# A change to a kernel

A Trainium2 kernel in raw Bass. Each change is traced through the code before it is run; then its result is given, and at the end why.

## The inputs

From the reference program:

~~~python
kernel_name = 'mk_gnn_ffn_d2_gnn_r8_97b356'
~~~

The reference program's inputs, by name, type and shape:

~~~text
x: float32 [12500, 256]
src: int32 [212500]
dst: int32 [212500]
edge_weight: float32 [212500]
L0_gnn_W1: float32 [256, 256]
L0_gnn_W2: float32 [256, 256]
L0_ffn_gamma: float32 [256]
L0_ffn_beta: float32 [256]
L0_ffn_Wr: float32 [256, 8]
L0_ffn_br: float32 [8]
L0_ffn_W1: float32 [8, 256, 512]
L0_ffn_b1: float32 [8, 512]
L0_ffn_W2: float32 [8, 512, 256]
L0_ffn_b2: float32 [8, 256]
L1_gnn_Wp: float32 [128, 256]
L1_gnn_bp: float32 [128]
L1_gnn_W1: float32 [256, 128]
L1_gnn_b1: float32 [256]
L1_gnn_W2: float32 [256, 128]
L1_gnn_b2: float32 [256]
L1_ffn_attention_mask: float32 [8, 1, 1, 512]
L1_ffn_wr: float32 [256, 1]
L1_ffn_br: float32 [1]
L1_ffn_w1: float32 [256, 1024]
L1_ffn_b1: float32 [1024]
L1_ffn_w2: float32 [1024, 256]
L1_ffn_b2: float32 [256]
~~~

## The kernel

This version passes the check below. Parts that the changes do not touch are left out, as marked.

~~~python
import numpy as np
import concourse.bass as bass
from concourse import mybir
from contextlib import ExitStack
# ... lines 5 to 10 stand in the diff
P = 128
N = 12500
E = 212500
D = 256
NB = -(-N // P)
# ... lines 16 to 22 stand in the diff
PJ = 128
H1 = 1024
HT1 = H1 // P
# ... lines 26 to 33 stand in the diff
C_GAMMA = C_B1 + NE * HT0
C_BETA = C_GAMMA + KD
# ... lines 36 to 39 left out
NCOL = C_WR1 + KD
# ... lines 41 to 46 left out
class At:
    def __init__(self, i, c):
        self.i, self.c = i, c
    def __sub__(self, d):
        return At(self.i, self.c - d)
    def __add__(self, d):
        return At(self.i, self.c + d)
    @property
    def par(self):
        return self.c % 2
    def times(self, m, add=0):
        if self.i is None:
            return self.c * m + add
        return self.i * (2 * m) + (self.c * m + add)
    def uses(self, m, add=0):
        if self.i is None:
            return (self.c // 2 + 1) * m + add
        return self.i * m + ((self.c // 2 + 1) * m + add)
def after(eng, sem, at, m=1, add=0):
    if at.i is not None:
        assert at.c * m + m + add > 0
    if at.c * m + m + add > 0:
        eng.wait_ge(sem, at.times(m, m + add))
def landed(eng, sems, at, m=16):
    assert at.i is None or at.c >= 0
    if at.c >= 0:
        eng.wait_ge(sems[at.par], at.uses(m))
def gnn_kernel(nc, xpad, edges, firsts, dstrun, wmoe1, wmoe2, gw0, wp, gw1, wf1, wf2, b2e, cols, rows, out):
    ctx = ExitStack()
    with ctx:
        def sb(name, shape, dt=f32):
            return ctx.enter_context(nc.sbuf_tensor(name, shape, dt))
        def sem(name):
# ... lines 80 to 109 stand in the diff
        wgt_t = sb("wgt_t", [P, NB + 1, WROWS])
# ... lines 111 to 126 stand in the diff
        wp_s = sb("wp_s", [P, KD, PJ])
# ... lines 128 to 130 left out
        b2e_s = sb("b2e_s", [NE, D])
        col = sb("col", [P, NCOL])
# ... lines 133 to 138 left out
        xnT = [sb(f"xnT{q}", [P, KD, P]) for q in range(2)]
        hs = [sb(f"hs{q}", [P, HT0, P]) for q in range(2)]
        acc = [sb(f"acc{q}", [P, D]) for q in range(2)]
# ... lines 142 to 145 left out
        rs = sb("rs", [P, 2, CH])
        inv = sb("inv", [P, 2, CH])
        mvc = [sb(f"mvc{q}", [P, CH, 2]) for q in range(2)]
        sm = sb("sm", [P, 8])
# ... lines 150 to 156 left out
        eq = sb("eq", [P, NE, NE])
        rank = sb("rank", [P, NE])
# ... lines 159 to 165 stand in the diff
        brow = sb("brow", [1, D])
# ... lines 167 to 176 left out
        k_cols = sb("k_cols", [P, 3], i32)
        k_f = sb("k_f", [P, 8])
        k_ix = sb("k_ix", [P, 1], i32)
# ... lines 180 to 185 stand in the diff
        first_f = sb("first_f", [P, CC])
        thr_i = sb("thr_i", [P, NB + 1], i32)
# ... lines 188 to 192 left out
        g_in = [sem(f"gathered{j}") for j in range(WROWS)]
        go_sp, go_gp, go_v, go_t = sem("go_sp"), sem("go_gp"), sem("go_v"), sem("go_t")
        s_dst, s_flag, s_flagp, s_zero = sem("dsts_in"), sem("flag_steps"), sem("flag_sum"), sem("zeros")
        k_zeroed, k_in, k_gather, k_v, k_sum, k_scatter = (sem("general_" + n) for n in ("zeroed", "edges_in", "gathered", "vector", "summed", "scattered"))
        k_low_ready = sem("general_low")
        s_rest = [pair("rest_in_l0_"), pair("rest_in_l1_")]
        s_par, s_first, s_w2 = sem("params"), sem("first_edges"), sem("moe_weights")
# ... lines 200 to 206 stand in the diff
        s_x0, s_bst, s_r, s_xn = (sem(n) for n in ("x0_ready", "b_stat_steps", "b_scale", "xn_ready"))
        s_iv, s_di = sem("b_inverse"), sem("d_inverse")
        s_xnTp, s_xnT, s_lgp, s_lg, s_rt, s_dl, s_ex, s_exs, s_wf = (
# ... lines 210 to 212 left out
        s_hps, s_h, s_y, s_acc = sem("hidden_sum"), sem("hidden_ready"), sem("y_sum"), sem("acc_ready")
# ... lines 214 to 218 left out
        u_idx, u_eq, u_oh, u_sum, u_sq, u_sqTp, u_sqT, u_gnn, u_x2, u_bst3, u_r, u_xn, u_base, u_xnTp, u_xnT, u_wp, u_wc, u_wts, u_hps, u_h, u_y, u_yw = (
            sem("l1_" + n) for n in ("idx", "eq", "onehot", "summed", "sqrt", "sqrt_T", "sqrtT_ready", "gnn", "x2_ready", "stat_steps", "scale",
                                     "xn_ready", "base_ready", "xn_T", "xnT_ready", "w_sum", "w_col", "w_kept", "hidden_sum", "hidden_ready", "y_sum", "yw_ready"))
# ... lines 222 to 229 stand in the diff
        LOOP0 = (NB - FRONT0) // 2
        def drive(eng, body, nsteps):
# ... lines 232 to 236 left out
            for s in range(FRONT0 + 2 * LOOP0, nsteps):
                body(At(None, s))
        def has(at, d):
# ... lines 240 to 245 stand in the diff
            return eng.value_load(flag_i[0:1, 0:1], min_val=0, max_val=1)
        def load_rest(sp, flag, layer, b):
# ... lines 248 to 254 left out
        def _(sp):
# ... lines 256 to 265 left out
            for dst, src in ((col[:, :], cols), (row[:, :], rows[0:1, :].broadcast_to([P, NROW])),
                             (wp_s[:, :, :], wp.rearrange("(k p) n -> p k n", p=P)),
# ... lines 268 to 288 stand in the diff
            def general(layer):
                width = (D, PJ)[layer]
# ... lines 291 to 378 left out
        def _(gp):
            gp.iota(iota_i[:, :], [[1, P]], base=0, channel_multiplier=0).then_inc(s_iota, 1)
            gp.iota(part_i[:, :], [[0, 1]], base=0, channel_multiplier=1).then_inc(s_iota, 1)
            gp.iota(thr_i[:, :], [[P, NB + 1]], base=0, channel_multiplier=0).then_inc(s_iota, 1)
            gp.iota(tri_i[:, :, :], [[-1, NE], [1, NE]], base=0, channel_multiplier=0).then_inc(s_iota, 1)
# ... lines 384 to 390 stand in the diff
            def general(layer):
                table = (t_xn, t_hp)[layer]
                width = (D, PJ)[layer]
                with gp.If(flag == 1):
                    gp.wait_ge(k_zeroed, 16 * (NB + 1) * (layer + 1))
# ... lines 396 to 402 stand in the diff
                                              compute_op=ALU.add).then_inc(k_scatter, 16)
                        gp.wait_ge(k_scatter, r * 16 + 16 * (ER * layer + 1))
# ... lines 405 to 408 left out
            def body(at):
# ... lines 410 to 413 left out
                for j in range(WROWS):
                    if j == WROWS - 1 and (at.i is not None or at.c + 1 < NB):
                        after(gp, s_sum, b - 1, WROWS)
# ... lines 417 to 423 stand in the diff
                gp.wait_ge(s_hpst[q], 16 * (NB // 2))
# ... lines 425 to 440 left out
        def _(v):
# ... lines 442 to 447 left out
            v.tensor_copy(part_f[:, :], part_i[:, :]).then_inc(s_const, 1)
            v.tensor_copy(thr_f[:, :], thr_i[:, :]).then_inc(s_const, 1)
# ... lines 450 to 455 stand in the diff
            cmp = oh[0][:, 0:11, :].rearrange("p j n -> p (j n)")[:, 0:(NB + 1) * CC].rearrange("p (b c) -> p b c", c=CC)
            v.tensor_tensor(cmp, first_f[:, :].unsqueeze(1).broadcast_to([P, NB + 1, CC]),
# ... lines 458 to 479 left out
            def chunk_stats(n):
                q = n.par
                landed(v, p_ld, n)
                for t in range(CH):
                    v.bn_stats(st[:, t, :], xin[q][:, t, :]).then_inc(p_bn, 1)
                after(v, p_bn, n, CH)
                v.sem_inc(go_v)
                for t in range(CH):
                    v.bn_aggr(mvc[q][:, t, :], st[:, t, :]).then_inc(p_mv, 1)
                after(v, p_mv, n, CH)
                v.tensor_scalar(rs[:, q, :], mvc[q][:, :, 1], EPS, None, ALU.add).then_inc(p_ve, 1)
                after(v, p_ve, n)
                after(v, p_rs, n - 2)
                v.reciprocal(inv[:, q, :], rs[:, q, :]).then_inc(p_iv, 1)
# ... lines 494 to 542 stand in the diff
            def general(layer):
                width = (D, PJ)[layer]
                dst_f, before, ok, here, off, to, dump, wone = (k_f[:, k:k + 1] for k in range(8))
                with v.If(flag == 1):
# ... lines 547 to 549 left out
                    with v.Fori(0, ER) as r:
                        v.wait_ge(k_in, r * 64 + 64 * (ER * layer + 1))
                        n = [0]
                        def link(ins):
                            n[0] += 1
                            ins.then_inc(k_v, 1)
                            v.wait_ge(k_v, r * KV + (KV * ER * layer + n[0]))
# ... lines 557 to 563 left out
                        link(v.tensor_scalar(to, off, here, dump, ALU.mult, ALU.add))
                        link(v.tensor_copy(k_ix[:, :], to))
# ... lines 566 to 578 stand in the diff
                N1 = at.i is not None or at.c + 1 < NB
# ... lines 580 to 615 left out
                if Dd:
                    after(v, s_dr, d)
                    after(v, s_dTp, d - 1)
                    v.tensor_scalar(xnd, acc[d.par][:, :], mvd[:, 0:1], rd[:, 0:1], ALU.subtract, ALU.mult).then_inc(s_dn, 1)
                if B:
# ... lines 621 to 626 stand in the diff
                    if e < 0:
                        landed(v, s_x1st, c - 2)
# ... lines 629 to 645 stand in the diff
                    lj = lg[:, :].unsqueeze(1).broadcast_to([P, NE, NE])
                    le = lg[:, :].unsqueeze(2).broadcast_to([P, NE, NE])
# ... lines 648 to 656 left out
                    after(v, s_rt, b, 8, -6)
# ... lines 658 to 663 stand in the diff
                    v.tensor_tensor(hq, hT[d.par][:, :], hT[d.par][:, :], ALU.mult).then_inc(s_hq, 1)
                if B:
# ... lines 666 to 671 left out
                    v.reciprocal(sm[:, 6:7], sm[:, 5:6]).then_inc(s_rt, 1)
# ... lines 673 to 684 stand in the diff
            v.tensor_tensor(brow[:, :], row[0:1, R_GB1:R_GB1 + D], row[0:1, R_GB2:R_GB2 + D], ALU.add).then_inc(s_brow, 1)
            def onehot1(b, g):
# ... lines 687 to 698 stand in the diff
            general(1)
# ... lines 700 to 749 left out
            def link(ins):
                nf[0] += 1
# ... lines 752 to 758 stand in the diff
            bits = cmpf.bitcast(i32)
# ... lines 760 to 771 left out
            def search(key, base, bits_, star):
                link(v.memset(cand, base + 2.0 ** (bits_ - 1)))
                link(v.memset(step, 2.0 ** (bits_ - 1)))
                n0 = done[0]
# ... lines 776 to 787 stand in the diff
            def wanted_less_above(key, star):
                v.tensor_scalar(cmpf, key, star, 0.0, ALU.is_gt, ALU.add, accum_out=count).then_inc(f_cnt, 1)
# ... lines 790 to 817 left out
        def _(a):
            def chunk_scale(n):
# ... lines 820 to 831 stand in the diff
                def gelu(e):
                    k = e % 2
# ... lines 834 to 842 stand in the diff
                    a.copy(xaT[:, :, :], ps[2][:, :].rearrange("p (k n) -> p k n", k=2 * KD)).then_inc(s_aggT, 1)
# ... lines 844 to 847 left out
                if B:
                    after(a, s_iv, b)
                    after(a, s_xn, b - 1)
                    a.activation(rb[:, :], sm[:, 7:8], ACT.Sqrt).then_inc(s_r, 1)
                if C:
# ... lines 853 to 872 stand in the diff
                    landed(a, s_htst, d - 2)
# ... lines 874 to 893 left out
            def body1(at):
# ... lines 895 to 911 left out
                if B:
                    after(a, u_xnTp, b)
                    after(a, u_hps, b - 2, 2)
                    a.copy(xnT[b.par][:, :, :], ps[2][:, 0:D].rearrange("p (k n) -> p k n", k=KD)).then_inc(u_xnT, 1)
# ... lines 916 to 939 stand in the diff
                with t.If(flag == 1):
# ... lines 941 to 950 stand in the diff
                def sums(g):
                    if g == 0:
# ... lines 953 to 982 stand in the diff
                if B:
                    after(t, s_xnT, b - 1, KD)
# ... lines 985 to 991 stand in the diff
                    last.then_inc(s_T, 1)
                if A:
                    sums(1)
                if B:
# ... lines 996 to 1000 left out
                    last.then_inc(s_gnn, 1)
                if C:
# ... lines 1003 to 1011 stand in the diff
                    for k in range(KD):
                        last = t.transpose(ps[2][:, k * P:(k + 1) * P], xn[:, k * P:(k + 1) * P], ident[:, :])
                    last.then_inc(s_xnTp, 1)
                if Dd:
# ... lines 1016 to 1018 left out
                    for k in range(KD):
# ... lines 1020 to 1028 stand in the diff
                    for k in range(KD):
                        last = t.matmul(ps[4][:, D:D + NE], xnT[b.par][:, k, :], col[:, C_WR0 + k * NE:C_WR0 + (k + 1) * NE],
                                        start=(k == 0), stop=(k == KD - 1))
                    last.then_inc(s_lgp, 1)
                if Dd:
# ... lines 1034 to 1037 left out
                    for k in range(KD):
                        last = t.matmul(ps[1 - at.par][:, D:D + P], wp_s[:, k, :], xndT[:, k, :], start=(k == 0), stop=(k == KD - 1))
# ... lines 1040 to 1056 stand in the diff
            t.wait_ge(s_brow, 1)
            general(1)
            def body1(at):
                A, B, C = has(at, 0), has(at, 1), has(at, 2)
                b, c = at - 1, at - 2
                def sums(g):
# ... lines 1063 to 1069 stand in the diff
                    sums(0)
# ... lines 1071 to 1139 left out
        gw0=np.concatenate([a(L0_gnn_W1).T, a(L0_gnn_W2).T], 1), wp=a(L1_gnn_Wp).T,
# ... lines 1141 to 1149 left out
~~~

## The check

Each version is built for the chip and then run in the instruction-level simulator with its race detector on. The run must end, and the outputs must be finite and agree with the reference within bounds. A version can fail by a data race, a semaphore race, a deadlock, NaN or inf, wrong values, a read of memory that it has not written, or a refusal by the build. The simulator fills memory that was never written with NaN and refuses most reads of bytes that still belong to an earlier tile.

## Change 1, to the kernel above

~~~diff
--- before.py
+++ after.py
@@ -5,6 +5,7 @@
 f32 = mybir.dt.float32
 i32 = mybir.dt.int32
 bf16 = mybir.dt.bfloat16
+f16 = mybir.dt.float16
 ALU = mybir.AluOpType
 ACT = mybir.ActivationFunctionType
 AX = mybir.AxisListType
@@ -16,7 +17,7 @@
 TAIL = N - (NB - 1) * P
 CC = 13
 ER = P * CC
-WROWS = 20
+WROWS = 19
 KD = D // P
 NE, H0 = 8, 512
 HT0 = H0 // P
@@ -26,8 +27,11 @@
 KEEP = int(0.5 * N) - 1
 EPS = 1e-5
 GRP = 2
-GW = WROWS // GRP
+GROUP = [range(0, WROWS // 2 + 1), range(WROWS // 2 + 1, WROWS)]
 GT = 5
+BANKS = [(k, range(j, min(j + GT, WROWS))) for k in range(3) for j in range(0, WROWS, GT)]
+WCH = 8
+WSZ = 2 * NE * 2 * P * H0 // P // WCH
 CH = 7
 NCH = NB // CH
 C_B1 = 0
@@ -80,30 +84,48 @@
             return ctx.enter_context(nc.semaphore(name))
         def pair(name):
             return [sem(name + "0"), sem(name + "1")]
-        t_xn = nc.dram_tensor("t_xn", [NB * P, D], f32).ap()
+        t_xn = nc.dram_tensor("t_xn", [NB * P, 2 * D], f16).ap()
         t_x1 = nc.dram_tensor("t_x1", [NB * P, D], f32).ap()
         t_ht = nc.dram_tensor("t_ht", [NB * P, PJ], f32).ap()
         t_hp = nc.dram_tensor("t_hp", [NB * P, PJ], f32).ap()
         t_base = nc.dram_tensor("t_base", [NB * P, D], f32).ap()
         ARENA = NB * D
         arena = sb("arena", [P, ARENA])
+        gap = 2 * WSZ
+        def raw(c):
+            return arena[:, c * WSZ:(c + 1) * WSZ]
+        def part(c, low):
+            return arena[:, gap + c * WSZ:gap + (c + 1) * WSZ].bitcast(f16)[:, low * WSZ:(low + 1) * WSZ]
         w1e = arena[:, 0:NE * KD * H0].rearrange("p (e k h) -> p e k h", e=NE, k=KD)
         w2e = arena[:, NE * KD * H0:NE * (KD * H0 + HT0 * D)].rearrange("p (e t d) -> p e t d", e=NE, t=HT0)
-        at0 = NE * (KD * H0 + HT0 * D)
-        win = arena[0:NB, at0:at0 + WROWS * 3 * P].bitcast(i32).rearrange("p (j k) -> p j k", j=WROWS)
+        w1s = [[part(e // 2, low)[:, e % 2 * KD * H0:(e % 2 + 1) * KD * H0].rearrange("p (k h) -> p k h", k=KD) for low in range(2)]
+               for e in range(NE)]
+        w2s = [[part(WCH // 2 + e // 2, low)[:, e % 2 * HT0 * D:(e % 2 + 1) * HT0 * D].rearrange("p (t d) -> p t d", t=HT0) for low in range(2)]
+               for e in range(NE)]
+        at_win = 2 * WSZ
+        win = arena[0:NB, at_win:at_win + WROWS * 3 * P].bitcast(i32).rearrange("p (j k) -> p j k", j=WROWS)
+        at_wf = at_win + WROWS * 3 * P
+        winf = [arena[0:NB, at_wf + k * WROWS * P:at_wf + (k + 1) * WROWS * P].rearrange("p (j k) -> p j k", j=WROWS) for k in range(2)]
+        at0 = gap + WCH * WSZ
+        xs = [[arena[:, (2 * q + low) * P:(2 * q + low + 1) * P].bitcast(f16).rearrange("p (k n) -> p k n", k=KD) for low in range(2)]
+              for q in range(2)]
+        hp16 = [[arena[:, 4 * P + (2 * q + low) * D:4 * P + (2 * q + low + 1) * D].bitcast(f16).rearrange("p (t n) -> p t n", t=HT0)
+                 for low in range(2)] for q in range(2)]
         spot = [at0]
         def l0(*shape):
             size = int(np.prod(shape))
             spot[0] += size
+            assert spot[0] <= ARENA
             flat = arena[:, spot[0] - size:spot[0]]
             if len(shape) == 1:
                 return flat
             return flat.rearrange("p (a b) -> p a b", a=shape[0])
         gw0_s = l0(KD, 2 * D)
-        xnb = [l0(D), l0(D)]
+        xnb = [l0(D).bitcast(f16), l0(D).bitcast(f16)]
         xnd = l0(D)
         xndT = l0(KD, P)
         hq = l0(P)
+        fch = [l0(CH * D), arena[:, at0 - CH * D:at0]]
         yw = arena
         src_t = sb("src_t", [P, NB + 1, WROWS], i32)
         dst_t = sb("dst_t", [P, NB + 1, WROWS], bf16)
@@ -111,16 +133,21 @@
         gbuf = sb("gbuf", [P, WROWS, D])
         oh = [sb(f"oh{q}", [P, WROWS, P]) for q in range(2)]
         gflat = gbuf[:, :, :].rearrange("p j d -> p (j d)")
+        gb16 = gflat.bitcast(f16).rearrange("p (j d) -> p j d", j=WROWS)
+        oh16 = [oh[0][:, :, :].rearrange("p j n -> p (j n)").bitcast(f16)[:, q * WROWS * P:(q + 1) * WROWS * P].rearrange("p (j n) -> p j n", j=WROWS)
+                for q in range(2)]
         xin = [gflat[:, q * CH * D:(q + 1) * CH * D].rearrange("p (t d) -> p t d", t=CH) for q in range(2)]
-        xno = [oh[q][:, 0:CH * D // P, :].rearrange("p j n -> p (j n)").rearrange("p (t d) -> p t d", t=CH)
+        xno = [oh[q][:, 0:CH * D // P, :].rearrange("p j n -> p (j n)").bitcast(f16).rearrange("p (t d) -> p t d", t=CH)
                for q in range(2)]
-        winf = gflat[0:NB, 0:WROWS * P].rearrange("p (j k) -> p j k", j=WROWS)
+        fch = [f.rearrange("p (t d) -> p t d", t=CH) for f in fch]
         idx = sb("idx", [P, 2, WROWS], i32)
         iota_f = sb("iota_f", [P, P])
         iota_i = sb("iota_i", [P, P], i32)
         part_i = sb("part_i", [P, 1], i32)
         part_f = sb("part_f", [P, 1])
         ident = sb("ident", [P, P])
+        ident16 = sb("ident16", [P, P], f16)
+        iota_b = sb("iota_b", [P, P], bf16)
         ones = sb("ones", [P, P])
         tri_i = sb("tri_i", [P, NE, NE], i32)
         tri = sb("tri", [P, NE, NE])
@@ -159,7 +186,16 @@
         ex = sb("ex", [P, NE])
         exs = sb("exs", [P, NE])
         wf = [sb(f"wf{q}", [P, NE]) for q in range(2)]
+        wfs = [sb(f"wfs{q}", [P, NE]) for q in range(2)]
         wfT = sb("wfT", [NE, P])
+        sq = sb("sq", [P, 5])
+        nrm = sb("nrm", [P, 5])
+        bnd = sb("bnd", [P, 4])
+        bnd_i = sb("bnd_i", [P, 4], i32)
+        scl_i = sb("scl_i", [P, 4], i32)
+        scl = scl_i[:, :].bitcast(f32)
+        prod = sb("prod", [P, 2])
+        unscl = sb("unscl", [P, 2])
         wts = sb("wts", [P, NB + 1])
         ps = [ctx.enter_context(nc.psum_tensor(f"ps{b}", [P, 512], f32)) for b in range(8)]
         wc = sb("wc", [P, 2])
@@ -180,6 +216,7 @@
         k_row, k_same, k_low, k_wgt = (oh[0][:, k, :] for k in range(4))
         k_row = k_row.bitcast(i32)
         k_got, k_out = gbuf[:, 0, :], gbuf[:, 1, :]
+        k_got16, k_wgt16 = k_got.bitcast(f16), k_wgt.bitcast(f16)[:, 0:P]
         t_rest = [nc.dram_tensor("t_rest0", [(NB + 1) * P, D], f32).ap(), nc.dram_tensor("t_rest1", [(NB + 1) * P, PJ], f32).ap()]
         rest = [[l0(D), l0(D)], [gbuf[:, q, PJ:2 * PJ] for q in range(2)]]
         first_i = sb("first_i", [P, CC], i32)
@@ -200,7 +237,9 @@
         s_iota, s_const, s_cnt, s_cntp, s_row = (sem(n) for n in ("iotas", "consts", "counted", "count_sum", "rows_of_windows"))
         s_win, s_winf, s_tp, s_tab = (sem(n) for n in ("windows", "windows_f", "window_T", "tables"))
         p_ld, p_st, p_bn, p_mv, p_rs, p_ve, p_xn = pair("p_load"), pair("p_store"), sem("p_bn"), sem("p_mv"), sem("p_rs"), sem("p_var_eps"), sem("p_xn")
-        p_iv = sem("p_inverse")
+        p_iv, p_hi, p_lo = sem("p_inverse"), sem("p_high"), sem("p_low")
+        s_sq, s_sqp, s_nrm, s_scl, s_whi, s_wlo = (sem(n) for n in ("squares", "squares_sum", "norms", "scales", "weights_high", "weights_low"))
+        s_xh, s_xl, s_hh, s_hl = sem("x_high"), sem("x_low"), sem("hidden_high"), sem("hidden_low")
         s_idx, s_oh, s_sum = sem("idx_ready"), sem("onehot_ready"), sem("window_summed")
         s_xb = pair("block_in")
         s_agg, s_T, s_aggT, s_gnn = sem("agg_ready"), sem("aggxn_T"), sem("aggT_ready"), sem("gnn_done")
@@ -222,8 +261,8 @@
         u_agg = sem("l1_agg_ready")
         u_iv = sem("l1_inverse")
         f_ld, f_st = pair("base_in"), pair("out_stored")
-        f_key, f_cnt, f_tot, f_g, f_step, f_c, f_set, f_mask, f_out, s_brow = (
-            sem("f_" + n) for n in ("keys", "count", "total", "grow", "halve", "cand", "set_up", "mask", "out_ready", "bias_row"))
+        f_key, f_cnt, f_tot, f_step, f_out, s_brow = (
+            sem("f_" + n) for n in ("keys", "count", "total", "step", "out_ready", "bias_row"))
         S0 = NB + 3
         S1 = NB + 2
         FRONT0 = 6
@@ -240,6 +279,7 @@
             if at.i is not None:
                 return True
             return 0 <= at.c - d < NB
+        MIDDLE = NCH // 2
         KV = 11
         def flagged(eng):
             eng.wait_ge(s_flag, 7)
@@ -268,21 +308,18 @@
                              (gw1_s[:, :, :], gw1.rearrange("(k p) n -> p k n", p=P)),
                              (wf1_s[:, :, :], wf1.rearrange("(k p) n -> p k n", p=P)),
                              (wf2_s[:, :, :], wf2.rearrange("(k p) n -> p k n", p=P)),
-                             (b2e_s[:, :], b2e)):
+                             (b2e_s[:, :], b2e), (gw0_s, gw0.rearrange("(k p) n -> p k n", p=P))):
                 sp.dma_start(dst, src).then_inc(s_par, 16)
             with sp.Fori(0, NCH // 2 - 1) as i:
                 for q in range(2):
                     n = At(i, 2 + q)
                     after(sp, p_xn, n - 2, CH)
                     load_x(n)
+                    after(sp, p_lo, n - 2)
                     store_xn(n - 2)
             for n in (At(None, NCH - 2), At(None, NCH - 1)):
-                after(sp, p_xn, n, CH)
+                after(sp, p_lo, n)
                 store_xn(n)
-            sp.wait_ge(s_tab, 3 * WROWS // GT)
-            sp.dma_start(gw0_s, gw0.rearrange("(k p) n -> p k n", p=P)).then_inc(s_par, 16)
-            sp.dma_start(w1e, wmoe1.rearrange("e (k p) h -> p e k h", p=P)).then_inc(s_w2, 16)
-            sp.dma_start(w2e, wmoe2.rearrange("e (t p) d -> p e t d", p=P)).then_inc(s_w2, 16)
             for q in range(2):
                 sp.wait_ge(p_st[q], 16 * (NCH // 2))
             flag = flagged(sp)
@@ -384,7 +421,7 @@
             gp.wait_ge(s_row, 3)
             for j in range(WROWS):
                 gp.indirect_dma_start(win[:, j, :], None, edges, bass.IndirectOffsetOnAxis(ap=rowi[:, j:j + 1], axis=0)).then_inc(s_win, 16)
-            gp.wait_ge(s_tab, 3 * WROWS // GT)
+            gp.wait_ge(s_tab, len(BANKS))
             for q in range(2):
                 gp.wait_ge(p_st[q], 16 * (NCH // 2))
             flag = flagged(gp)
@@ -396,7 +433,7 @@
                     with gp.Fori(0, ER) as r:
                         gp.wait_ge(k_in, r * 64 + 64 * (ER * layer + 1))
                         gp.sem_inc(go_gp)
-                        gp.indirect_dma_start(k_got[:, 0:width], None, table, bass.IndirectOffsetOnAxis(ap=k_cols[:, 0:1], axis=0)).then_inc(k_gather, 16)
+                        gp.indirect_dma_start((k_got16, k_got[:, 0:width])[layer], None, table, bass.IndirectOffsetOnAxis(ap=k_cols[:, 0:1], axis=0)).then_inc(k_gather, 16)
                         gp.wait_ge(k_v, r * KV + KV * (ER * layer + 1))
                         gp.sem_inc(go_gp)
                         gp.indirect_dma_start(t_rest[layer], bass.IndirectOffsetOnAxis(ap=k_ix[:, 0:1], axis=0), k_out[:, 0:width], None,
@@ -417,7 +454,7 @@
                         gp.tensor_copy(idx[:, 1 - q, :], src_t[:, bass.ds((b + 1).times(1), 1), :].rearrange("p a j -> p (a j)")).then_inc(s_idx, 1)
                     after(gp, s_sum, b - 1, WROWS, j + 1 - WROWS)
                     gp.sem_inc(go_gp)
-                    gp.indirect_dma_start(gbuf[:, j, :], None, t_xn, bass.IndirectOffsetOnAxis(ap=idx[:, q, j:j + 1], axis=0)).then_inc(g_in[j], 16)
+                    gp.indirect_dma_start(gb16[:, j, :], None, t_xn, bass.IndirectOffsetOnAxis(ap=idx[:, q, j:j + 1], axis=0)).then_inc(g_in[j], 16)
             drive(gp, body, S0)
             gp.wait_ge(s_idx, NB + 1)
             for q in range(2):
@@ -450,6 +487,8 @@
             v.tensor_scalar(tri[:, :, :], tri_i[:, :, :], 0.0, None, ALU.is_lt).then_inc(s_const, 1)
             v.wait_ge(s_const, 8)
             v.tensor_scalar(ident[:, :], iota_f[:, :], part_f[:, 0:1], None, ALU.is_equal).then_inc(s_const, 1)
+            v.tensor_scalar(ident16[:, :], iota_f[:, :], part_f[:, 0:1], None, ALU.is_equal).then_inc(s_const, 1)
+            v.tensor_copy(iota_b[:, :], iota_f[:, :]).then_inc(s_const, 1)
             v.wait_ge(s_first, 16)
             v.tensor_copy(first_f[:, :], first_i[:, :]).then_inc(s_cnt, 1)
             v.wait_ge(s_cnt, 1)
@@ -494,49 +533,55 @@
             def chunk_norm(n):
                 q = n.par
                 after(v, p_rs, n)
-                landed(v, p_st, n - 2)
+                after(v, p_lo, n - 2)
                 for t in range(CH):
-                    v.tensor_scalar(xno[q][:, t, :], xin[q][:, t, :], mvc[q][:, t, 0:1], rs[:, q, t:t + 1], ALU.subtract, ALU.mult).then_inc(p_xn, 1)
+                    v.tensor_scalar(fch[q][:, t, :], xin[q][:, t, :], mvc[q][:, t, 0:1], rs[:, q, t:t + 1], ALU.subtract, ALU.mult).then_inc(p_xn, 1)
+            def chunk_low(n):
+                after(v, p_hi, n)
+                v.tensor_tensor(xno[n.par][:, :, D:2 * D], fch[n.par], xno[n.par][:, :, 0:D], ALU.subtract).then_inc(p_lo, 1)
+            def chunk_step(n):
+                chunk_stats(n + 1)
+                chunk_low(n)
+                chunk_norm(n + 1)
             chunk_stats(At(None, 0))
-            chunk_stats(At(None, 1))
             chunk_norm(At(None, 0))
-            chunk_norm(At(None, 1))
-            chunk_stats(At(None, 2))
-            with v.Fori(0, NCH // 2 - 2) as i:
+            for n in range(3):
+                chunk_step(At(None, n))
+            with v.Fori(0, (MIDDLE - 3) // 2) as i:
                 for q in range(2):
-                    chunk_stats(At(i, 3 + q))
-                    chunk_norm(At(i, 2 + q))
-            chunk_stats(At(None, NCH - 1))
-            chunk_norm(At(None, NCH - 2))
-            chunk_norm(At(None, NCH - 1))
+                    chunk_step(At(i, 3 + q))
             v.wait_ge(s_win, 16 * WROWS)
-            for q in range(2):
-                v.wait_ge(p_st[q], 16 * (NCH // 2))
             blk0 = sm[0:NB, 0:1]
             v.tensor_scalar(blk0, part_f[0:NB, 0:1], float(P), None, ALU.mult).then_inc(s_winf, 1)
             v.wait_ge(s_winf, 1)
-            v.tensor_scalar(oh[0][0:NB, :, :], win[:, :, P:2 * P], blk0, None, ALU.subtract).then_inc(s_winf, 1)
-            v.tensor_copy(winf, win[:, :, 0:P]).then_inc(s_winf, 1)
-            v.tensor_copy(oh[1][0:NB, :, :], win[:, :, 2 * P:3 * P].bitcast(f32)).then_inc(s_winf, 1)
-            for g in range(3 * WROWS // GT):
-                k, j0 = g // (WROWS // GT), g % (WROWS // GT) * GT
+            v.tensor_scalar(winf[0], win[:, :, P:2 * P], blk0, None, ALU.subtract).then_inc(s_winf, 1)
+            v.tensor_copy(winf[1], win[:, :, 0:P]).then_inc(s_winf, 1)
+            for g, (k, js) in enumerate(BANKS):
                 v.wait_ge(s_tp, g + 1)
                 dst = (dst_t, src_t, wgt_t)[k]
-                to, of = dst[:, 0:NB, j0:j0 + GT].rearrange("p b j -> p j b"), ps[g % 8][:, 0:GT * NB].rearrange("p (j b) -> p j b", j=GT)
+                to = dst[:, 0:NB, js[0]:js[-1] + 1].rearrange("p b j -> p j b")
+                of = ps[g % 8][:, 0:len(js) * NB].rearrange("p (j b) -> p j b", j=len(js))
                 if k == 0:
                     v.tensor_scalar(to, of, away[:, 0:1], None, ALU.subtract).then_inc(s_tab, 1)
                 else:
                     v.tensor_copy(to, of).then_inc(s_tab, 1)
+            with v.Fori(0, (NCH - 1 - MIDDLE) // 2) as i:
+                for q in range(2):
+                    chunk_step(At(i, MIDDLE + q))
+            chunk_low(At(None, NCH - 1))
             v.wait_ge(s_par, 16 * 8)
             def onehot(b, g):
                 q = b.par
                 if g == 0:
                     after(v, s_sum, b - 2, WROWS)
-                d = dst_t[:, bass.ds(b.times(1), 1), g * GW:(g + 1) * GW].rearrange("p a j -> p (a j)")
-                v.tensor_tensor(oh[q][:, g * GW:(g + 1) * GW, :], iota_f[:, :].unsqueeze(1).broadcast_to([P, GW, P]),
-                                d.unsqueeze(2).broadcast_to([P, GW, P]), ALU.is_equal).then_inc(s_oh, 1)
-            v.wait_ge(s_tab, 3 * WROWS // GT)
-            v.wait_ge(s_tp, 3 * WROWS // GT)
+                j0, size = GROUP[g][0], len(GROUP[g])
+                d = dst_t[:, bass.ds(b.times(1), 1), j0:j0 + size].rearrange("p a j -> p (a j)")
+                v.tensor_tensor(oh16[q][:, j0:j0 + size, :], iota_b[:, :].unsqueeze(1).broadcast_to([P, size, P]),
+                                d.unsqueeze(2).broadcast_to([P, size, P]), ALU.is_equal).then_inc(s_oh, 1)
+            v.wait_ge(s_tab, len(BANKS))
+            v.wait_ge(s_tp, len(BANKS))
+            for q in range(2):
+                v.wait_ge(p_st[q], 16 * (NCH // 2))
             for q in range(2):
                 v.memset(rest[0][q], 0.0).then_inc(s_zero, 1)
             flag = flagged(v)
@@ -566,13 +611,33 @@
                         if layer:
                             link(v.tensor_scalar(k_wgt, k_same, k_cols[:, 2:3].bitcast(f32), None, ALU.mult))
                         else:
-                            link(v.tensor_copy(k_wgt, k_same))
+                            link(v.tensor_copy(k_wgt16, k_same))
                         v.wait_ge(k_sum, r + (ER * layer + 1))
                         link(v.tensor_copy(k_out[:, 0:width], ps[0][:, 0:width]))
                 v.sem_inc(go_v)
             general(0)
             for g in range(GRP):
                 onehot(At(None, 0), g)
+            v.wait_ge(s_nrm, 1)
+            v.tensor_copy(bnd[:, 0:2], nrm[:, 0:2]).then_inc(s_scl, 1)
+            v.tensor_scalar(bnd[:, 2:3], nrm[:, 3:4], float(D) ** 0.5, nrm[:, 4:5], ALU.mult, ALU.add).then_inc(s_scl, 1)
+            v.wait_ge(s_scl, 2)
+            v.tensor_scalar(bnd[:, 3:4], bnd[:, 2:3], nrm[:, 0:1], nrm[:, 2:3], ALU.mult, ALU.add).then_inc(s_scl, 1)
+            v.wait_ge(s_scl, 3)
+            v.tensor_scalar(bnd[:, :], bnd[:, :], 2.0 ** -40, None, ALU.max).then_inc(s_scl, 1)
+            v.wait_ge(s_scl, 4)
+            v.tensor_scalar(bnd_i[:, :], bnd[:, :].bitcast(i32), 0x7f800000, None, ALU.bitwise_and).then_inc(s_scl, 1)
+            v.wait_ge(s_scl, 5)
+            v.tensor_scalar(scl_i[:, :], bnd_i[:, :], -1.0, float((127 + 127 + 14) << 23), ALU.mult, ALU.add).then_inc(s_scl, 1)
+            v.wait_ge(s_scl, 6)
+            v.tensor_tensor(prod[:, :], scl[:, 0:2], scl[:, 2:4], ALU.mult).then_inc(s_scl, 1)
+            v.wait_ge(s_scl, 7)
+            v.reciprocal(unscl[:, :], prod[:, :]).then_inc(s_scl, 1)
+            v.wait_ge(s_scl, 8)
+            for n, c in enumerate(reversed(range(WCH))):
+                w = 2 * c // WCH
+                v.wait_ge(s_whi, n + 1)
+                v.scalar_tensor_tensor(part(c, 1), raw(c), scl[:, w:w + 1], part(c, 0), ALU.mult, ALU.subtract).then_inc(s_wlo, 1)
             def body(at):
                 A, B, C, Dd = has(at, 0), has(at, 1), has(at, 2), has(at, 3)
                 nxt = at + 1
@@ -621,6 +686,10 @@
                     after(v, s_r, b)
                     after(v, s_xnTp, b - 1)
                     v.tensor_scalar(xn[:, :], x0[b.par][:, :], mv[:, 0, 0:1], rb[:, 0:1], ALU.subtract, ALU.mult).then_inc(s_xn, 1)
+                def low(e):
+                    k = e % 2
+                    after(v, s_hh, c, NE, e + 1 - NE)
+                    v.scalar_tensor_tensor(hp16[k][1], hs[k][:, :, :], scl[:, 3:4], hp16[k][0], ALU.mult, ALU.subtract).then_inc(s_hl, 1)
                 def accumulate(e):
                     yp = ps[(3, 7)[(e + 1) % 2]][:, 0:D]
                     after(v, s_y, c, NE + 1, e + 1 - NE)
@@ -629,17 +698,21 @@
                         v.tensor_tensor(acc[c.par][:, :], yp, x0[c.par][:, :], ALU.add).then_inc(s_acc, 1)
                     else:
                         after(v, s_acc, c, NE + 1, e - NE)
-                        v.scalar_tensor_tensor(acc[c.par][:, :], yp, wf[c.par][:, e:e + 1], acc[c.par][:, :], ALU.mult, ALU.add).then_inc(s_acc, 1)
-                if C:
+                        v.scalar_tensor_tensor(acc[c.par][:, :], yp, wfs[c.par][:, e:e + 1], acc[c.par][:, :], ALU.mult, ALU.add).then_inc(s_acc, 1)
+                if C:
+                    low(0)
+                    low(1)
                     accumulate(-1)
+                    low(2)
                     accumulate(0)
-                    accumulate(1)
                 if N1:
                     onehot(nxt, 0)
                 if C:
-                    accumulate(2)
-                    accumulate(3)
-                if B:
+                    low(3)
+                    accumulate(1)
+                if B:
+                    after(v, s_xh, b)
+                    v.scalar_tensor_tensor(xs[b.par][1], xnT[b.par][:, :, :], scl[:, 2:3], xs[b.par][0], ALU.mult, ALU.subtract).then_inc(s_xl, 1)
                     after(v, s_lgp, b)
                     v.tensor_tensor(lg[:, :], ps[4][:, D:D + NE], row[:, R_BR0:R_BR0 + NE], ALU.add).then_inc(s_lg, 1)
                     after(v, s_lg, b)
@@ -658,6 +731,9 @@
                     v.tensor_tensor(gt[:, :, :], gt[:, :, :], eq[:, :, :], ALU.add).then_inc(s_rt, 1)
                     after(v, s_rt, b, 8, -3)
                     v.tensor_reduce(rank[:, :], gt[:, :, :], AX.X, ALU.add).then_inc(s_rt, 1)
+                if C:
+                    low(4)
+                    accumulate(2)
                 if Dd:
                     after(v, s_hT, d)
                     after(v, s_hpT, d - 1)
@@ -673,12 +749,17 @@
                     after(v, s_rt, b, 8, 0)
                     after(v, s_acc, b - 2, NE + 1)
                     v.tensor_scalar(wf[b.par][:, :], exs[:, :], sm[:, 6:7], None, ALU.mult).then_inc(s_wf, 1)
-                if C:
-                    accumulate(4)
-                    accumulate(5)
+                    v.tensor_scalar(wfs[b.par][:, :], exs[:, :], sm[:, 6:7], unscl[:, 1:2], ALU.mult, ALU.mult).then_inc(s_wf, 1)
+                if C:
+                    low(5)
+                    accumulate(3)
                 if N1:
                     onehot(nxt, 1)
                 if C:
+                    low(6)
+                    accumulate(4)
+                    low(7)
+                    accumulate(5)
                     accumulate(6)
                     accumulate(7)
             drive(v, body, S0)
@@ -687,12 +768,13 @@
                 q = b.par
                 if g == 0:
                     after(v, u_sum, b - 2, WROWS)
-                d = dst_t[:, bass.ds(b.times(1), 1), g * GW:(g + 1) * GW].rearrange("p a j -> p (a j)")
-                w = wgt_t[:, bass.ds(b.times(1), 1), g * GW:(g + 1) * GW].rearrange("p a j -> p (a j)")
-                o = oh[q][:, g * GW:(g + 1) * GW, :]
-                v.tensor_tensor(o, iota_f[:, :].unsqueeze(1).broadcast_to([P, GW, P]), d.unsqueeze(2).broadcast_to([P, GW, P]), ALU.is_equal).then_inc(u_eq, 1)
+                j0, size = GROUP[g][0], len(GROUP[g])
+                d = dst_t[:, bass.ds(b.times(1), 1), j0:j0 + size].rearrange("p a j -> p (a j)")
+                w = wgt_t[:, bass.ds(b.times(1), 1), j0:j0 + size].rearrange("p a j -> p (a j)")
+                o = oh[q][:, j0:j0 + size, :]
+                v.tensor_tensor(o, iota_f[:, :].unsqueeze(1).broadcast_to([P, size, P]), d.unsqueeze(2).broadcast_to([P, size, P]), ALU.is_equal).then_inc(u_eq, 1)
                 after(v, u_eq, b, GRP, g + 1 - GRP)
-                v.tensor_tensor(o, o, w.unsqueeze(2).broadcast_to([P, GW, P]), ALU.mult).then_inc(u_oh, 1)
+                v.tensor_tensor(o, o, w.unsqueeze(2).broadcast_to([P, size, P]), ALU.mult).then_inc(u_oh, 1)
             v.wait_ge(s_sum, NB * WROWS)
             v.wait_ge(s_oh, GRP * (NB + 1))
             v.wait_ge(s_hp, NB)
@@ -752,7 +834,7 @@
                 ins.then_inc(f_key, 1)
                 v.wait_ge(f_key, nf[0])
             v.wait_ge(u_wts, NB)
-            v.wait_ge(s_const, 9)
+            v.wait_ge(s_const, 11)
             link(v.tensor_scalar(node, thr_f[:, 0:NB], part_f[:, 0:1], None, ALU.add))
             link(v.tensor_scalar(valid, node, float(N), None, ALU.is_lt))
             link(v.tensor_scalar(cmpf, wts[:, 0:NB], 0.0, None, ALU.add))
@@ -776,12 +858,12 @@
                 with v.Fori(0, bits_) as i:
                     v.tensor_scalar(cmpf, key, cand, 0.0, ALU.is_ge, ALU.add, accum_out=count).then_inc(f_cnt, 1)
                     v.wait_ge(f_tot, i + (n0 + 1))
-                    v.tensor_scalar(grow, ps[0][:, 0:1], want, step, ALU.is_ge, ALU.mult).then_inc(f_g, 1)
-                    v.wait_ge(f_g, i + (n0 + 1 - extra[0]))
+                    v.tensor_scalar(grow, ps[0][:, 0:1], want, step, ALU.is_ge, ALU.mult).then_inc(f_step, 1)
+                    v.wait_ge(f_step, i * 3 + (3 * (n0 - extra[0]) + 1))
                     v.tensor_scalar(step, step, 0.5, None, ALU.mult).then_inc(f_step, 1)
-                    v.wait_ge(f_step, i + (n0 + 1 - extra[0]))
-                    v.tensor_scalar(cand, grow, cand, step, ALU.add, ALU.subtract).then_inc(f_c, 1)
-                    v.wait_ge(f_c, i + (n0 + 1 - extra[0]))
+                    v.wait_ge(f_step, i * 3 + (3 * (n0 - extra[0]) + 2))
+                    v.tensor_scalar(cand, grow, cand, step, ALU.add, ALU.subtract).then_inc(f_step, 1)
+                    v.wait_ge(f_step, i * 3 + (3 * (n0 - extra[0]) + 3))
                 done[0] += bits_
                 link(v.tensor_scalar(star, cand, -0.5, None, ALU.add))
             extra = [0]
@@ -820,12 +902,44 @@
                 after(a, p_iv, n)
                 after(a, p_xn, n - 2, CH)
                 a.activation(rs[:, n.par, :], inv[:, n.par, :], ACT.Sqrt).then_inc(p_rs, 1)
+            def chunk_high(n):
+                after(a, p_xn, n, CH)
+                landed(a, p_st, n - 2)
+                a.copy(xno[n.par][:, :, 0:D], fch[n.par]).then_inc(p_hi, 1)
+            def chunk_step(n):
+                chunk_high(n)
+                chunk_scale(n + 1)
             chunk_scale(At(None, 0))
-            chunk_scale(At(None, 1))
-            with a.Fori(0, NCH // 2 - 1) as i:
+            for n in range(3):
+                chunk_step(At(None, n))
+            with a.Fori(0, (MIDDLE - 3) // 2) as i:
                 for q in range(2):
-                    chunk_scale(At(i, 2 + q))
+                    chunk_step(At(i, 3 + q))
+            a.wait_ge(s_tab, len(BANKS))
+            a.dma_start(w1e, wmoe1.rearrange("e (k p) h -> p e k h", p=P)).then_inc(s_w2, 16)
+            a.dma_start(w2e, wmoe2.rearrange("e (t p) d -> p e t d", p=P)).then_inc(s_w2, 16)
+            with a.Fori(0, (NCH - 1 - MIDDLE) // 2) as i:
+                for q in range(2):
+                    chunk_step(At(i, MIDDLE + q))
+            chunk_high(At(None, NCH - 1))
             a.wait_ge(s_par, 16 * 8)
+            a.wait_ge(s_w2, 32)
+            a.wait_ge(p_lo, NCH)
+            waste = arena[:, WCH * WSZ:WCH * WSZ + gap].bitcast(f16)
+            for k, of in enumerate((arena[:, 0:2 * gap], arena[:, 2 * gap:4 * gap], col[:, C_B1:C_B1 + NE * HT0],
+                                    col[:, C_GAMMA:C_GAMMA + KD], col[:, C_BETA:C_BETA + KD])):
+                if k:
+                    a.wait_ge(s_sq, k)
+                a.activation(waste[:, 0:of.shape[1]], of, ACT.Square, accum_out=sq[:, k:k + 1]).then_inc(s_sq, 1)
+            a.wait_ge(s_sqp, 1)
+            a.activation(nrm[:, :], ps[7][:, 0:5], ACT.Sqrt).then_inc(s_nrm, 1)
+            a.wait_ge(s_scl, 8)
+            for n, c in enumerate(reversed(range(WCH))):
+                w = 2 * c // WCH
+                if n >= 2:
+                    a.wait_ge(s_wlo, n - 1)
+                a.activation(part(c, 0), raw(c), ACT.Identity, scale=scl[:, w:w + 1]).then_inc(s_whi, 1)
+            a.wait_ge(s_wlo, WCH)
             def body(at):
                 B, C, Dd = has(at, 1), has(at, 2), has(at, 3)
                 b, c, d = at - 1, at - 2, at - 3
@@ -834,9 +948,12 @@
                     for t in range(HT0):
                         if t == 0:
                             after(a, s_hps, c, NE, e + 1 - NE)
-                            after(a, s_y, c, NE + 1, e - NE - 1)
+                            after(a, s_hl, c, NE, e - 1 - NE)
                         a.activation(hs[k][:, t, :], ps[5 + k][:, t * P:(t + 1) * P], ACT.Gelu,
-                                     bias=col[:, C_B1 + e * HT0 + t:C_B1 + e * HT0 + t + 1]).then_inc(s_h, 1)
+                                     bias=col[:, C_B1 + e * HT0 + t:C_B1 + e * HT0 + t + 1], scale=unscl[:, 0:1]).then_inc(s_h, 1)
+                    after(a, s_h, c, NE * HT0, (e + 1 - NE) * HT0)
+                    after(a, s_y, c, NE + 1, e - NE - 1)
+                    a.activation(hp16[k][0], hs[k][:, :, :], ACT.Identity, scale=scl[:, 3:4]).then_inc(s_hh, 1)
                 if B:
                     after(a, s_T, b)
                     after(a, s_gnn, b - 1)
@@ -853,20 +970,24 @@
                     gelu(0)
                     gelu(1)
                     gelu(2)
-                    gelu(3)
                 if B:
                     after(a, s_xnTp, b)
                     if Dd:
                         after(a, s_dTp, d)
-                    after(a, s_hps, b - 2, NE)
+                    after(a, s_lgp, b - 2)
+                    after(a, s_xl, b - 2)
                     for k in range(KD):
                         a.activation(xnT[b.par][:, k, :], ps[2][:, k * P:(k + 1) * P], ACT.Identity,
                                      bias=col[:, C_BETA + k:C_BETA + k + 1], scale=col[:, C_GAMMA + k:C_GAMMA + k + 1]).then_inc(s_xnT, 1)
+                    after(a, s_xnT, b, KD)
+                    after(a, s_hps, b - 2, NE)
+                    a.activation(xs[b.par][0], xnT[b.par][:, :, :], ACT.Identity, scale=scl[:, 2:3]).then_inc(s_xh, 1)
                 if Dd:
                     after(a, s_dTp, d)
                     after(a, s_hj, d - 1)
                     a.copy(xndT, ps[2][:, D:2 * D].rearrange("p (k n) -> p k n", k=KD)).then_inc(s_dT, 1)
                 if C:
+                    gelu(3)
                     gelu(4)
                 if Dd:
                     after(a, s_hj, d)
@@ -916,24 +1037,25 @@
             drive(a, body1, S1)
         @block.tensor
         def _(t):
-            t.wait_ge(s_const, 9)
+            t.wait_ge(s_const, 11)
             t.wait_ge(s_cnt, 3)
             t.matmul(ps[0][0:NB, 0:1], cnt[:, 0:NB], ones[:, 0:1], start=True, stop=True)
             t.matmul(ps[0][0:NB, 1:2], cnt[:, 1:NB + 1], ones[:, 0:1], start=True, stop=True).then_inc(s_cntp, 1)
             t.wait_ge(s_flag, 5)
             t.matmul(ps[0][:, 2:3], ones[:, :], bad[:, 2:3], start=True, stop=True).then_inc(s_flagp, 1)
             t.wait_ge(s_flag, 7)
-            t.wait_ge(s_winf, 4)
-            for g in range(3 * WROWS // GT):
-                k, j0 = g // (WROWS // GT), g % (WROWS // GT) * GT
+            t.wait_ge(s_winf, 3)
+            for g, (k, js) in enumerate(BANKS):
                 if g >= 8:
                     t.wait_ge(s_tab, g - 7)
-                w = (oh[0][0:NB, :, :], winf, oh[1][0:NB, :, :])[k]
-                for j in range(GT):
-                    last = t.transpose(ps[g % 8][:, j * NB:(j + 1) * NB], w[:, j0 + j, :], ident[0:NB, 0:NB])
+                w = (winf[0], winf[1], win[:, :, 2 * P:3 * P].bitcast(f32))[k]
+                for n, j in enumerate(js):
+                    last = t.transpose(ps[g % 8][:, n * NB:(n + 1) * NB], w[:, j, :], ident[0:NB, 0:NB])
                 last.then_inc(s_tp, 1)
-            t.wait_ge(s_tab, 3 * WROWS // GT)
+            t.wait_ge(s_tab, len(BANKS))
             t.wait_ge(s_par, 16 * 8)
+            t.wait_ge(s_sq, 5)
+            t.matmul(ps[7][:, 0:5], ones[:, :], sq[:, :], start=True, stop=True).then_inc(s_sqp, 1)
             flag = flagged(t)
             def general(layer):
                 width = (D, PJ)[layer]
@@ -941,10 +1063,13 @@
                     with t.Fori(0, ER) as r:
                         t.wait_ge(k_v, r * KV + KV * (ER * layer + 1) - 1)
                         t.wait_ge(k_gather, r * 16 + 16 * (ER * layer + 1))
-                        t.matmul(ps[0][:, 0:width], k_wgt, k_got[:, 0:width], start=True, stop=True).then_inc(k_sum, 1)
+                        if layer:
+                            t.matmul(ps[0][:, 0:width], k_wgt, k_got[:, 0:width], start=True, stop=True).then_inc(k_sum, 1)
+                        else:
+                            t.matmul(ps[0][:, 0:D], k_wgt16, k_got16[:, 0:D], start=True, stop=False)
+                            t.matmul(ps[0][:, 0:D], k_wgt16, k_got16[:, D:2 * D], start=False, stop=True).then_inc(k_sum, 1)
                 t.sem_inc(go_t)
             general(0)
-            t.wait_ge(s_w2, 32)
             def body(at):
                 A, B, C, Dd = has(at, 0), has(at, 1), has(at, 2), has(at, 3)
                 b, c, d = at - 1, at - 2, at - 3
@@ -953,30 +1078,34 @@
                         after(t, s_agg, at - 2)
                         after(t, s_hp, at - 4)
                     after(t, s_oh, at, GRP, g + 1 - GRP)
-                    for j in range(g * GW, (g + 1) * GW):
+                    for j in GROUP[g]:
                         t.wait_ge(g_in[j], at.times(16, 16))
-                        t.matmul(ps[at.par][:, 0:D], oh[at.par][:, j, :], gbuf[:, j, :], start=(j == 0), stop=(j == WROWS - 1)).then_inc(s_sum, 1)
+                        t.matmul(ps[at.par][:, 0:D], oh16[at.par][:, j, :], gb16[:, j, 0:D], start=(j == 0), stop=False)
+                        t.matmul(ps[at.par][:, 0:D], oh16[at.par][:, j, :], gb16[:, j, D:2 * D], start=False, stop=(j == WROWS - 1)).then_inc(s_sum, 1)
+                PARTS = ((0, 0), (0, 1), (1, 0))
                 def hidden(e):
                     k = e % 2
-                    if True:
-                        after(t, s_h, c, NE * HT0, (e - 1) * HT0 - NE * HT0)
+                    after(t, s_h, c, NE * HT0, (e - 1 - NE) * HT0)
                     if e == 0:
-                        after(t, s_xnT, c, KD)
+                        after(t, s_xl, c)
+                        after(t, s_wlo, At(None, 0), WCH)
                     for h in range(HT0):
                         for kk in range(KD):
-                            last = t.matmul(ps[5 + k][:, h * P:(h + 1) * P], w1e[:, e, kk, h * P:(h + 1) * P], xnT[c.par][:, kk, :],
-                                            start=(kk == 0), stop=(kk == KD - 1))
+                            for n, (wl, xl) in enumerate(PARTS):
+                                last = t.matmul(ps[5 + k][:, h * P:(h + 1) * P], w1s[e][wl][:, kk, h * P:(h + 1) * P], xs[c.par][xl][:, kk, :],
+                                                start=(kk == 0 and n == 0), stop=(kk == KD - 1 and n == 2))
                     last.then_inc(s_hps, 1)
                 def y(e):
                     yp = ps[(3, 7)[(e + 1) % 2]][:, 0:D]
-                    after(t, s_acc, c, NE + 1, max(e, 0) - 1 - NE if e else -1 - NE)
+                    after(t, s_acc, c, NE + 1, e - 1 - NE)
                     if e < 0:
                         after(t, s_wfT, c)
                         t.matmul(yp, wfT[:, :], b2e_s[:, :], start=True, stop=True).then_inc(s_y, 1)
                         return
+                    after(t, s_hl, c, NE, e + 1 - NE)
                     for h in range(HT0):
-                        after(t, s_h, c, NE * HT0, e * HT0 + h + 1 - NE * HT0)
-                        last = t.matmul(yp, hs[e % 2][:, h, :], w2e[:, e, h, :], start=(h == 0), stop=(h == HT0 - 1))
+                        for n, (wl, hl) in enumerate(PARTS):
+                            last = t.matmul(yp, hp16[e % 2][hl][:, h, :], w2s[e][wl][:, h, :], start=(h == 0 and n == 0), stop=(h == HT0 - 1 and n == 2))
                     last.then_inc(s_y, 1)
                 if A:
                     sums(0)
@@ -985,7 +1114,9 @@
                     after(t, s_dT, d - 1)
                     landed(t, s_xb, b, 32)
                     for k in range(KD):
-                        last = t.transpose(ps[2][:, k * P:(k + 1) * P], xnb[b.par][:, k * P:(k + 1) * P], ident[:, :])
+                        for low in range(2):
+                            t.matmul(ps[2][:, k * P:(k + 1) * P], xnb[b.par][:, low * D + k * P:low * D + (k + 1) * P], ident16[:, :],
+                                     start=(low == 0), stop=(low == 1))
                     after(t, s_agg, b)
                     for k in range(KD):
                         last = t.transpose(ps[2][:, D + k * P:D + (k + 1) * P], agg_s[:, k * P:(k + 1) * P], ident[:, :])
@@ -1003,9 +1134,8 @@
                     y(-1)
                     hidden(0)
                     hidden(1)
+                    hidden(2)
                     y(0)
-                    hidden(2)
-                    y(1)
                     hidden(3)
                 if B:
                     after(t, s_xn, b)
@@ -1020,9 +1150,9 @@
                         last = t.transpose(ps[2][:, D + k * P:D + (k + 1) * P], xnd[:, k * P:(k + 1) * P], ident[:, :])
                     last.then_inc(s_dTp, 1)
                 if C:
+                    y(1)
+                    hidden(4)
                     y(2)
-                    hidden(4)
-                    y(3)
                 if B:
                     after(t, s_xnT, b, KD)
                     after(t, s_x0, b)
@@ -1040,17 +1170,18 @@
                     last.then_inc(s_hj, 1)
                 if C:
                     hidden(5)
+                    y(3)
+                    hidden(6)
                     y(4)
-                    hidden(6)
-                    y(5)
-                if B:
-                    after(t, s_wf, b)
+                if B:
+                    after(t, s_wf, b, 2, -1)
                     t.transpose(ps[4][0:NE, D + NE:D + NE + P], wf[b.par][:, :], ident[:, :]).then_inc(s_wfTp, 1)
                 if Dd:
                     after(t, s_hq, d)
                     t.transpose(ps[1 - at.par][:, D + P:D + 2 * P], hq, ident[:, :]).then_inc(s_hpT, 1)
                 if C:
                     hidden(7)
+                    y(5)
                     y(6)
                     y(7)
             drive(t, body, S0)
@@ -1063,7 +1194,7 @@
                     if g == 0:
                         after(t, u_agg, at - 2)
                     after(t, u_oh, at, GRP, g + 1 - GRP)
-                    for j in range(g * GW, (g + 1) * GW):
+                    for j in GROUP[g]:
                         t.wait_ge(g_in[j], at.times(16, 16 * (NB + 1)))
                         t.matmul(ps[at.par][:, 0:PJ], oh[at.par][:, j, :], gbuf[:, j, 0:PJ], start=(j == 0), stop=(j == WROWS - 1)).then_inc(u_sum, 1)
                 if A:
~~~

### Trace

1. Inventory, in diff order.
- WROWS 20→19, GROUP = 0..9 and 10..18, BANKS = 3 × 4 = 12 groups. WSZ = 2048 words.
- t_xn becomes f16 high and low. The arena is re-laid: raw, part, win, winf, xs, hp16, fch.
- gb16 and oh16 are f16 views. ident16 and iota_b are new (s_const 9→11). New scale tiles and wfs.
- New semaphores p_hi, p_lo, s_sq, s_sqp, s_nrm, s_scl, s_whi, s_wlo, s_xh, s_xl, s_hh, s_hl. f_g and f_c fold into f_step.
- sync: gw0 joins the parameter list and stores wait on p_lo. Weight loads move to scalar. gpsimd gathers into gb16.
- vector: chunk_norm/low, tables in mid-loop, scale chain, low(e), reordered accumulate.
- scalar: chunk_high, norms, weight split, gelu with hp16.
- tensor: 12 table groups, norm sum in ps[7], three-part products, new order of hidden/y, a new s_acc wait in y.

2. Arena space. ARENA = 98·256 = 25088 words. gap = 4096, so part(7) ends at 20480 = at0. win takes 4096..11392 and winf 11392..16256. gw0_s ends at 21504, xnb at 22016, xnd at 22272, xndT at 22528, hq at 22656, fch[0] at 24448 and both rest tiles at 24960. fch[1] is 18688..20480, clear of winf. All fits.

3. Does the weight DMA (0..16384) overwrite win or winf too early? `a.wait_ge(s_tab, len(BANKS))` comes after every evacuation, hence after every transpose. Ordered.

4. Chunk pipeline, NCH = 14, MIDDLE = 7. Vector steps n = 0..2, then 3..6, tables, then 7..12, then `chunk_low(13)`. Scalar does the same n and ends with `chunk_high(13)`. xno[q] is rewritten after `landed(a, p_st, n - 2)`, and fch[q] after `after(v, p_lo, n - 2)`, which follows p_hi of that chunk. sync stores 0..11 in six trips, then 12 and 13. At the tables the vector engine has finished norm(7), whose p_rs comes from scalar's scale(7), issued before its s_tab wait. No cycle.

5. Tables. s_winf reaches 3 and tensor waits for 3. Tensor reads win's weights, ordered through the vector engine's s_win wait. The widest group is 5·98 = 490 columns. Reuse of ps[g % 8] waits for s_tab g-7.

6. iota_b is written late on the vector engine, with no vector wait for s_const 11 before onehot. The DRAIN is no protection for a same-engine read-after-write, says the Trainium skill's VectorE page. Here tensor runs `t.wait_ge(s_const, 11)` before any transpose, and the vector engine waits on s_tp before onehot. That chain orders it.

7. Parameters: col, row, wp, gw1, wf1, wf2, b2e, gw0 = 8, matching 16·8.

8. Norms. waste is 16384..20480, overlapping fch[1], and is written after `a.wait_ge(p_lo, NCH)`. It holds 8192 f16, equal to the widest source. ps[7] is free once s_tab is 12. Scales: (268 − e)<<23 with e ≥ 87 is at most 181<<23, exact in fp32 and inside int32. The scale is 2^(14−E), so bounded values stay under 2^15. unscl[:,0] inverts w1·x and unscl[:,1] inverts w2·h.

9. Weight split: c = 7 goes to 18432..20480 and 6 to 16384..18432. c = 5 lands on raw(7) with `s_wlo` ≥ 1. xs and hp16 use 0..1536, after `a.wait_ge(s_wlo, WCH)`. hidden(0) waits for s_xl and s_wlo 8.

10. Window sums. oh16[0] and oh16[1] split oh[0] at 2432 f16 each. Each j issues high then low with start only at j = 0, and s_sum rises on the second. In ps[2], each start clears the bank's bits, but its own low product follows directly, so its columns' bits are set. Complete groups are kept as data.

11. Order inside step C. gelu(e) needs hidden(e), low(e−2) and y(e−2). Tensor goes y(−1), h0, h1, h2, y0, h3, then y1, h4, y2, h5, y3, h6, y4, h7, y5, y6, y7. gelu(2) needs y(0), issued after h2, which needs only gelu(0). gelu(3) needs y(1), which needs low(1) and accumulate(−1). Vector's low(3) comes before its xs low part, while scalar puts xh before gelu(3). No cycle appears.

12. The wait in y: `after(t, s_acc, c, NE + 1, e - 1 - NE)` gives 9c + 9 + e − 9 = 9c + e. accumulate(e) raises s_acc to 9c + e + 2. For e ≥ 1 the previous user of the bank is y(e−2), freed at 9c + e: exact. For e = 0 the bank is ps[7], last used by y(6) of c−1 and freed at 9c − 1, while 9c is awaited. Fine.

13. e = −1 separately: index (e+1)%2 = 0, bank ps[3]. y(7) has (8)%2 = 0, also ps[3]. Nine uses per block is odd, so y(−1) of c follows y(7) of c−1 in one bank. That is freed by accumulate(7) of c−1, at 9(c−1)+9 = 9c. The new wait is 9c − 1, accumulate(6) only. The removed expression gave add = −1−NE = −9, exactly 9c.

14. Does another wait cover it? In a middle step tensor first runs `after(t, s_agg, b)`. The writer of agg_s is not printed. If it is the vector engine at the head of the same step, that wait covers accumulate(7). Waits on s_oh do not: onehot(nxt, 1) precedes accumulate(6) and (7).

15. Last C step, at = NB+1 = 99: A and B are false (99 and 98 are not below 98), C has c = 97. Sums, s_agg and the gnn block are skipped. Tensor's y(−1) waits only for s_acc ≥ 872 and s_wfT of block 97. The wfT transpose was issued before hidden(7) and y(7) of block 96. The ACT lines that copy wfT are not printed, but that copy belongs to a transpose earlier than y(7), with no printed reason to wait for accumulate(7). accumulate(7) of 96 raises s_acc to 873. The matmul with start=True into ps[3][:, 0:256] directly follows y(7) on the tensor queue, while the vector engine reads the same columns. The Dd block, with its waits, comes after y(−1).

16. The Trainium skill's PSUM page says a TensorE write and a VectorE read of one bank and quadrant at once raise PSUM_COLLISION and mostly return wrong data. Even without overlap in time, nothing orders the two.

17. Remaining: the search folds three semaphores into f_step with targets 3k+1, 3k+2, 3k+3, increments in matching order. wfs is written after s_wf's first increment, and tensor waits for the first via add −1, which is what it reads.

18. Weighing: layouts, splits and pipeline orders close. The finding is the reduced wait of y(−1) on ps[3], exposed at the drain step where B is absent. A data race is forecast, ahead of any wrong numbers it could cause.

Verdict before the run: it fails with a data race (chance of passing: 10 in 100).

### Result

The version failed with a data race.

~~~text
PsumBankConflict: PSUM bank conflict (core 0): DVE READ(ps3) and the earlier PE WRITE(ps3) both use PSUM bank 3, partitions 0-31, and nothing orders them: the earlier instruction is PE instruction #33769 and engine DVE is only synchronized with PE instructions through #33768.
Prior Instruction I-9702 :  PE Matmult wait:S[wfT_ready]>=98 out=[dt.float32@ps3_set:[[512, 128], [1, 256]]] in=[dt.float32@b2e_s_set:[[256, 8], [1, 256]], dt.float32@wfT_set:[[128, 8], [1, 128]]] start_tensor_calc=True stop_tensor_calc=True tile_size=(32, 128) tile_position=(0, 0)  update:S[y_sum]++1
Current Instruction I-4180 : DVE TensorScalarPtr wait:S[acc_ready]>=872 out=[dt.float32@acc0_set:[[256, 128], [1, 256]]] in=[dt.float32@ps3_set:[[512, 128], [1, 256]], dt.float32@wfs0_set+7:[[8, 128], [1, 1]], dt.float32@acc0_set:[[256, 128], [1, 256]]] op0=AluOpType.mult reverse0=False op1=AluOpType.add reverse1=False apply_transpose=False is_tensor_scalar_addr=False is_scalar_tensor_tensor=True is_tensor_tensor_scan=False negate_second_output=False  update:S[acc_ready]++1
~~~

## Trying a fix

Steps 13 and 15 found it. PE's earlier write, with wfT_ready >= 98, is `y(-1)` of block 97; DVE's read at acc_ready >= 872, using wfs0+7 and acc0, is `accumulate(7)` of block 96. The repair must restore the wait for 9c.

~~~diff
--- before.py
+++ after.py
@@ -1098,5 +1098,5 @@
                 def y(e):
                     yp = ps[(3, 7)[(e + 1) % 2]][:, 0:D]
-                    after(t, s_acc, c, NE + 1, e - 1 - NE)
+                    after(t, s_acc, c, NE + 1, max(e, 0) - 1 - NE)
                     if e < 0:
                         after(t, s_wfT, c)
~~~

For `y(-1)` the target becomes 9c, so block 97 waits for 873, which `accumulate(7)` of block 96 raises. That accumulate needs only `y(7)`, already issued, so no cycle arises. Targets for e >= 0 stay as they were, and c = 0 needs no wait. The printed waits of `hidden`, `gelu` and `low` also close. What remains is the unreached part: the last drain steps, layer 1, the search through `f_step`, and the numerical bounds. Chance of passing: 85 in 100.

The patched version passed the check.

The pass confirms that 9c restores the missing order. It does not isolate the closings of `hidden`, `gelu` and `low`, and the patched version was not run on a chip. The patch cures the fault; it gives up the unsafe overlap of `y(-1)` with the previous block's `accumulate(7)`. "needs only `y(7)`" is false: `after(v, s_acc, c, NE + 1, e - NE)` makes that accumulate wait for `accumulate(6)` too. There is still no cycle.

## Why change 1 failed

The deciding rule, from the message and the Trainium skill's PSUM page, is that two engines' accesses to one bank and quadrant must be ordered. Before the change, `max(e, 0)` gave y(-1) that order at every step; in middle steps `after(t, s_agg, b)` likely gave it too, though its producer is not printed. The page measures wrong reads from such collisions, and an early overwrite would also corrupt the sum, so the result on a chip could be wrong too (not run).

The trace in hindsight. The right cause was reached, and steps 13 and 15, which decided it, hold. Step 14 rested on the unprinted writer of agg_s and left the middle steps open; the message shows only one pair of blocks, so that cover remains likely rather than shown. Step 15 also leaned on the unprinted wfT copy; the message settles that it gives no order, as the matmul waited on wfT_ready yet stood unordered. The pass of the patched version supports the closings of steps 2 to 11 and 17 as far as the simulator checks them. The trace named no second fault, and none showed.

To carry over. When a semaphore offset that was clamped for a first index is simplified, compute the awaited count for that index against the last reader of the same PSUM bank in the previous block. If the count falls short, another wait may still give the order, but it must do so at every step, the drain steps where other blocks' waits are skipped included.
